# A change to a kernel

A Trainium2 kernel in raw Bass. Each change is traced through the code before it is run; then its result is given, and at the end why.

## The inputs

From the reference program:

~~~python
kernel_name = 'mk_early_fusion_d2_tok_img1024_r4_8a9f63'
~~~

The reference program's inputs, by name, type and shape:

~~~text
x: float32 [32, 3, 96, 96]
txt: float32 [32, 32, 256]
L0_tok_W: float32 [256, 768]
L0_tok_b: float32 [256]
L0_attn_Wq: float32 [256, 256]
L0_attn_bq: float32 [256]
L0_attn_Wk: float32 [256, 256]
L0_attn_bk: float32 [256]
L0_attn_Wv: float32 [256, 256]
L0_attn_bv: float32 [256]
L0_attn_Wo: float32 [256, 256]
L0_attn_bo: float32 [256]
L0_ffn_router_w: float32 [64, 256]
L0_ffn_e_bias: float32 [64]
L0_ffn_Wg: float32 [64, 256, 128]
L0_ffn_Wu: float32 [64, 256, 128]
L0_ffn_Wd: float32 [64, 128, 256]
L0_ffn_SWg: float32 [256, 256]
L0_ffn_SWu: float32 [256, 256]
L0_ffn_SWd: float32 [256, 256]
L1_attn_W_A: float32 [16, 256]
L1_attn_W_V: float32 [256, 256]
L1_attn_W_O: float32 [256, 256]
L1_attn_b_O: float32 [256]
L1_ffn_W1: float32 [8, 256, 1024]
L1_ffn_b1: float32 [8, 1024]
L1_ffn_W2: float32 [8, 1024, 256]
L1_ffn_b2: float32 [8, 256]
L1_ffn_Wr: float32 [256, 8]
L1_ffn_br: float32 [8]
~~~

## The kernel

This version passes the check below. Parts that the changes do not touch are left out, as marked.

~~~python
import concourse.bass as bass
from concourse import mybir
from contextlib import ExitStack
import numpy as np
P = 128
D = 256
DC = D // P
B = 32
NPATCH = 36
NTXT = 32
S = NPATCH + NTXT
T = B * S
NT = T // P
# ... lines 14 to 16 left out
HD = D // H
# ... lines 18 to 21 left out
E0, K0, I0 = 64, 8, 128
# ... lines 23 to 46 left out
AX = mybir.AxisListType
# ... lines 48 to 82 left out
def early_fusion(nc, a, out, upto=99):
    ctx = ExitStack()
    with ctx:
        k = {}
        def sb(name, shape, dt=fp32, stack=ctx):
            return stack.enter_context(nc.sbuf_tensor(name, shape, dt))
# ... lines 89 to 91 left out
        _, at = constants()
# ... lines 93 to 98 left out
        _, w2, b1, b2 = late_weights
# ... lines 100 to 117 left out
def sems(nc, k, prefix, names):
    made = [nc.alloc_semaphore(f"{prefix}_{n}") for n in names.split()]
    k["stage_sems"] += made
    return made
def ring_sems(nc, k, name, n):
    return sems(nc, k, name, " ".join(str(i) for i in range(n)))
# ... lines 124 to 127 left out
def embed_and_norm(nc, a, k):
# ... lines 129 to 133 left out
    with ExitStack() as st:
# ... lines 135 to 143 left out
        pt = st.enter_context(nc.psum_tensor("emb_pt", [P, 3, 512], fp32))
        pn = st.enter_context(nc.psum_tensor("emb_pn", [P, 3, 512], fp32))
        (consts_in, bias_in, attn_in, txt_in, sums, moved, txt_placed, turned, placed, stated, measured, eps_set, rooted, inverted,
         normed, turned_back, turn_moved) = sems(
# ... lines 148 to 156 left out
        ident = k["const"]("ident")
        with nc.Block() as block:
# ... lines 159 to 175 left out
            def _(act):
# ... lines 177 to 194 left out
                def move_turned(i):
                    for t in range(*BATCHES[i]):
                        act.wait_ge(turned_back, t + 1)
                        nc.scalar.activation(xT[:, :, t * P:(t + 1) * P],
                                             pn[:, t % 3, 0:D].rearrange("p (c n) -> p c n", c=DC),
                                             ACT.Copy).then_inc(turn_moved, 1)
# ... lines 201 to 258 left out
            def _(dve):
                for i in range(NB):
                    lo, hi = BATCHES[i]
                    for n in range(lo, hi + 2):
                        if n < hi:
                            dve.wait_ge(turned, n + 1)
                            nc.vector.tensor_copy(h[:, n, :], pt[:, n % 3, 0:D]).then_inc(placed, 1)
# ... lines 266 to 272 left out
                    nc.vector.reciprocal(rstd[:, lo:hi], std[:, lo:hi]).then_inc(inverted, 1)
                    dve.wait_ge(measured, hi)
                    dve.wait_ge(inverted, i + 1)
                    for t in range(lo, hi):
                        nc.vector.tensor_scalar(xn[:, t, :], h[:, t, :], mv[:, t, 0:1], rstd[:, t:t + 1],
                                                ALU.subtract, ALU.mult).then_inc(normed, 1)
def window_attention(nc, a, k, m, aT, wo):
    h, xT = k["h"], k["xT"]
    ident = k["const"]("ident")
# ... lines 282 to 284 left out
    with ExitStack() as st:
# ... lines 286 to 297 left out
        outs = sb("outs", [S, 2, P])
# ... lines 299 to 303 left out
        (block_copied, keys_spread, ones_set, scored, masked, turned, weighted, jobs_done, jobs_moved,
         peaked, shifted, exped, turn_moved, inverted, normalised, biased) = sems(
# ... lines 306 to 337 left out
        with nc.Block() as block:
# ... lines 339 to 346 left out
            def _(pool):
# ... lines 348 to 351 left out
                def add_bias(t):
                    nc.gpsimd.tensor_tensor(h[:, t, :], h[:, t, :], bo[:, :], ALU.add).then_inc(biased, 1)
                def body(blk, table):
                    for step in range(UNITS):
# ... lines 356 to 365 left out
                        nc.gpsimd.tensor_tensor(
                            kheads[:, step % 2, :, :],
                            kT[:, c, b * S:(b + 1) * S].unsqueeze(1).broadcast_to([P, HC, S]),
                            head_of, ALU.mult).then_inc(keys_spread, 1)
# ... lines 370 to 378 left out
            def _(pe):
# ... lines 380 to 388 left out
                def do_job(blk, n, job):
                    kind, which = job
                    pe.wait_ge(jobs_moved, job_count(blk, n))
                    if kind == "out":
                        unit = blk * UNITS + which - 4
                        pe.wait_ge(normalised, unit + 1)
                        nc.tensor.transpose(pjob[:, 0:S], outs[:, which % 2, :], ident[0:S, 0:S]).then_inc(jobs_done, 1)
# ... lines 396 to 453 left out
                for step in range(4):
                    pe.wait_ge(jobs_moved, done + step)
                    pe.wait_ge(normalised, n_units + step - 3)
                    nc.tensor.transpose(pjob[:, 0:S], outs[:, step % 2, :], ident[0:S, 0:S]).then_inc(jobs_done, 1)
# ... lines 458 to 463 left out
            def _(dve):
                def normalise(unit, slot):
                    dve.wait_ge(weighted, unit + 1)
                    out3 = pout[0:S, 0:HC * VW].rearrange("q (m v) -> q m v", v=VW)
                    nc.vector.reciprocal(invsum[:, slot, :], out3[:, :, HD]).then_inc(inverted, 1)
                    dve.wait_ge(inverted, unit + 1)
                    nc.vector.tensor_tensor(outs[:, slot, :].rearrange("q (m v) -> q m v", v=HD), out3[:, :, 0:HD],
                                            invsum[:, slot, :].unsqueeze(2).broadcast_to([S, HC, HD]),
                                            ALU.mult).then_inc(normalised, 1)
# ... lines 473 to 496 left out
            def _(act):
                scale = float(HD) ** -0.5
                def move_job(blk, n, job):
# ... lines 500 to 503 left out
                    elif kind == "v":
                        nc.scalar.activation(vals[:, which, :, 0:HD],
                                             pjob[0:S, 0:D].rearrange("s (m v) -> s m v", v=HD),
                                             ACT.Copy).then_inc(jobs_moved, 1)
# ... lines 508 to 521 left out
                def move_turned(unit, slot):
                    act.wait_ge(turned, unit + 1)
                    nc.scalar.activation(four(probsT[:, slot, :, :]),
                                         pturn[0:S, :, 0:4 * S].rearrange("q g (m n) -> q g m n", n=S),
                                         ACT.Copy).then_inc(turn_moved, 1)
# ... lines 527 to 557 left out
def places(k, st, name, E, K, n_slots):
    sb = lambda n, s, d=fp32: k["sb"](f"{name}_{n}", s, d, st)
    return dict(
        E=E, K=K, n_slots=n_slots, token="token" if K == K0 else "token_1",
        chosen=sb("chosen", [P, NT, E]),
        chosen_b=sb("chosen_b", [P, NT, E], bf16),
        before_b=sb("before_b", [P, P], bf16),
        ones_b=sb("ones_b", [P, P], bf16),
        iota_h=sb("iota_h", [P, SLOTS0], fp16),
        rank=sb("rank", [P, NT, E]),
        off=sb("off", [P, NT + 1, E]),
# ... lines 569 to 577 left out
def count_places_1(nc, dve, link, r, prank, ptotal, ranks_ready, totals_ready):
# ... lines 579 to 591 left out
    link(vt(r["rank"][:, :, :], prank.rearrange("p (t e) -> p t e", e=E1), by_tile, ALU.add))
    link(vt(r["rank"][:, :, :], r["rank"][:, :, :], r["base"][:, :].unsqueeze(1).broadcast_to([P, NT, E1]), ALU.add))
    link(vt(r["rank"][:, :, :], r["rank"][:, :, :], r["chosen"][:, :, :], ALU.mult))
    link(nc.vector.tensor_reduce(r["slot"][:, :, 0], r["rank"][:, :, :], AX.X, ALU.max))
# ... lines 596 to 600 left out
def one_hots_1(nc, dve, k, r, link, hot):
    vt = nc.vector.tensor_tensor
    iota = r["iota_h"]
    for lo, hi in HOT_PARTS:
# ... lines 605 to 609 left out
        vt(r["hi_hot"][:, lo:hi, :], r["hi_is"][:, lo:hi, :], wide(r["token_h"], SLOTS1), ALU.mult).then_inc(hot, 1)
# ... lines 611 to 617 left out
def count_places(nc, dve, link, r, pcount, ranks_ready, totals_ready, ranks_out):
    E, K = r["E"], r["K"]
    dve.wait_ge(ranks_ready, 1)
    for t0, n, ap in banks(pcount, E):
        last = nc.vector.tensor_copy(r["rank"][:, t0:t0 + n, :], ap)
    link(last)
    last_out = nc.vector.memset(r["off"][:, 0, :], 0.0)
# ... lines 625 to 627 left out
    for t0, n, ap in banks(pcount, E):
        for t in range(t0, t0 + n):
            link(nc.vector.tensor_tensor(r["off"][:, t + 1, :], r["off"][:, t, :], ap[:, t - t0, :], ALU.add))
    link(nc.vector.tensor_scalar(r["tiles_i"][:, :], r["off"][:, NT, :], float(P - 1), None, ALU.add))
# ... lines 632 to 635 left out
    link(nc.vector.tensor_scalar(r["base"][:, :], r["base"][:, :], float(P), 1.0, ALU.mult, ALU.add))
    link(nc.vector.tensor_tensor(r["rank"][:, :, :], r["rank"][:, :, :], r["off"][:, 0:NT, :], ALU.add))
    link(nc.vector.tensor_tensor(r["rank"][:, :, :], r["rank"][:, :, :],
                                 r["base"][:, :].unsqueeze(1).broadcast_to([P, NT, E]), ALU.add))
    link(nc.vector.tensor_tensor(r["rank"][:, :, :], r["rank"][:, :, :], r["chosen"][:, :, :], ALU.mult))
    for t in range(NT):
        last = nc.vector.max(r["slot8"][:, t, :], r["rank"][:, t, :])
# ... lines 643 to 649 left out
def tile_experts(nc, k, link, r, counted):
    E = r["E"]
# ... lines 652 to 656 left out
def turn_experts(nc, k, pe, r, prow, counted, row_turned):
    pe.wait_ge(counted, 1)
    for q in range(2):
        mm = nc.tensor.matmul(prow[:, q * P:(q + 1) * P], r["tile_expert"][:, q:q + 1], k["const"]("ident"),
# ... lines 661 to 668 left out
def attention_and_mixture_0(nc, a, k):
    with ExitStack() as st:
        sb = lambda n, s, d=fp32: k["sb"](f"m0_{n}", s, d, st)
        x_rows = nc.dram_tensor("m0_x_rows", (T, D), fp32).ap()
        y_rows = nc.dram_tensor("m0_y_rows", (SLOTS0 * P, D), fp32).ap()
        coef = sb("coef", [P, NT, E0])
        ids = sb("ids", [P, SLOTS0], u32)
        tile_expert_row = sb("tile_expert_row", [1, 2 * P], i32)
        r = places(k, st, "m0", E0, K0, SLOTS0)
        with ExitStack() as js:
            jb = lambda n, s, d=fp32: k["sb"](f"m0_{n}", s, d, js)
            m = dict(coef=coef, ids=ids, tile_expert_row=tile_expert_row, x_rows=x_rows,
                     router=jb("router", [P, DC, E0]), e_bias=jb("e_bias", [P, E0]),
                     up=jb("shared_up", [P, DC, 2 * D]), down=jb("shared_down", [P, DC, D]))
            m["routing_in"], = sems(nc, k, "m0j", "routing_in")
            aT = jb("aT", [P, DC, T])
            wo = jb("wo", [P, DC, D])
            window_attention(nc, a, k, m, aT, wo)
            join_and_route(nc, k, m, r, aT, wo)
# ... lines 688 to 694 stand in the diff
    coef, ids, tile_expert_row, x_rows = m["coef"], m["ids"], m["tile_expert_row"], m["x_rows"]
    router, e_bias, up, down = m["router"], m["e_bias"], m["up"], m["down"]
    routing_in = m["routing_in"]
    BATCHES = [(0, 2), (2, 6), (6, 10), (10, 14), (14, NT)]
    batch_of = {t: n for n, (lo, hi) in enumerate(BATCHES) for t in range(lo, hi)}
    with ExitStack() as rs:
# ... lines 701 to 704 left out
        biased = rb("biased", [P, NT, E0])
# ... lines 706 to 717 left out
        pup = rs.enter_context(nc.psum_tensor("m0_pup", [P, 2, 512], fp32))
# ... lines 719 to 723 left out
        (projected, added, stated, measured, eps_set, rooted, inverted, normed, turned, turn_moved, rows_out, logits, scored,
         chain, chosen_ready, set_up, ranks, ranks_out, totals, hot, hot_used, tabled, experts_counted, row_turned, up_done,
         far_ready, low_ready, up_moved, hid_ready, down_done, down_moved, shared_added) = sems(
            nc, k, "m0r", "projected added stated measured eps_set rooted inverted normed turned turn_moved rows_out logits "
            "scored chain chosen_ready set_up ranks ranks_out totals hot hot_used tabled experts_counted row_turned up_done "
            "far_ready low_ready up_moved hid_ready down_done down_moved shared_added")
        with nc.Block() as block:
            @block.sync
            def _(sp):
                for t in range(NT):
                    sp.wait_ge(normed, t + 1)
                    sp.dma_start(x_rows[t * P:(t + 1) * P, :], xn[:, t, :]).then_inc(rows_out, 16)
                sp.wait_ge(rows_out, NT * 16)
            @block.gpsimd
            def _(pool):
                nc.gpsimd.memset(eps[:, :], EPS).then_inc(eps_set, 1)
                nc.gpsimd.tensor_copy(r["before_b"][:, :], k["const"]("before")).then_inc(set_up, 1)
# ... lines 741 to 743 left out
                for t in range(NT):
# ... lines 745 to 747 left out
                    nc.gpsimd.tensor_tensor(hid[:, t % 2, :], gate_act[:, t % 2, :], up_sb[:, t % 2, :],
                                            ALU.mult).then_inc(hid_ready, 1)
# ... lines 750 to 757 left out
            def _(act):
                act.wait_ge(eps_set, 1)
                def score_bank(n):
                    t0, count, ap = list(banks(pcount, E0))[n]
                    act.wait_ge(logits, t0 + count)
                    nc.scalar.activation(score[:, t0:t0 + count, :], ap, ACT.Sigmoid).then_inc(scored, 1)
                for n, (lo, hi) in enumerate(BATCHES):
                    act.wait_ge(measured, hi)
                    nc.scalar.activation(std[:, lo:hi], mv[:, lo:hi, 1], ACT.Sqrt, bias=eps[:, 0:1]).then_inc(rooted, 1)
                    for t in range(lo, hi):
                        act.wait_ge(turned, t + 1)
                        nc.scalar.activation(xT[:, :, t * P:(t + 1) * P],
                                             pturn[:, t % 2, 0:D].rearrange("p (c n) -> p c n", c=DC),
                                             ACT.Copy).then_inc(turn_moved, 1)
                for n in range(3):
                    score_bank(n)
                def move_down(t):
# ... lines 775 to 777 left out
                    nc.scalar.activation(down_sb[:, t % 2, :], pdown[:, t % 2, 0:D], ACT.Copy).then_inc(down_moved, 1)
                for t in range(NT):
# ... lines 780 to 783 left out
                    nc.scalar.activation(up_sb[:, t % 2, :], pup[:, t % 2, D:2 * D], ACT.Copy).then_inc(up_moved, 1)
# ... lines 785 to 789 left out
            def _(pe):
                def project(t):
                    if t >= 2:
                        pe.wait_ge(added, t - 1)
# ... lines 794 to 796 left out
                    mm.then_inc(projected, 1)
# ... lines 798 to 804 left out
                def route(t):
# ... lines 806 to 810 left out
                    mm.then_inc(logits, 1)
# ... lines 812 to 837 left out
                pe.wait_ge(added, NT)
                RANKED = 9
                for t in range(NT):
# ... lines 841 to 849 left out
                    if t == RANKED:
                        pe.wait_ge(set_up, 3)
                        pe.wait_ge(chosen_ready, 1)
                        counts(r["before_b"][:, :]).then_inc(ranks, 1)
# ... lines 854 to 860 left out
            def _(dve):
                def add(t):
                    dve.wait_ge(projected, t + 1)
                    nc.vector.tensor_tensor(h[:, t, :], h[:, t, :], pproj[:, t % 2, 0:D], ALU.add).then_inc(added, 1)
                def state(t):
                    dve.wait_ge(added, t + 1)
                    nc.vector.bn_stats(stats[:, t, :], h[:, t, :]).then_inc(stated, 1)
                def measure(t):
                    dve.wait_ge(stated, t + 1)
                    nc.vector.bn_aggr(mv[:, t, :], stats[:, t, :]).then_inc(measured, 1)
                def normalise(n):
                    lo, hi = BATCHES[n]
                    dve.wait_ge(rooted, n + 1)
                    nc.vector.reciprocal(rstd[:, lo:hi], std[:, lo:hi]).then_inc(inverted, 1)
                    dve.wait_ge(measured, hi)
                    dve.wait_ge(inverted, n + 1)
                    for t in range(lo, hi):
                        nc.vector.tensor_scalar(xn[:, t, :], h[:, t, :], mv[:, t, 0:1], rstd[:, t:t + 1],
                                                ALU.subtract, ALU.mult).then_inc(normed, 1)
# ... lines 880 to 890 left out
                def link(ins):
                    done[0] += 1
                    ins.then_inc(chain, 1)
                    dve.wait_ge(chain, done[0])
# ... lines 895 to 928 left out
                nc.vector.tensor_scalar(r["chosen_b"][:, :, :], r["rank"][:, :, :], REPLACED, None, ALU.is_equal)\
                    .then_inc(chosen_ready, 1)
                link(nc.vector.tensor_scalar(r["chosen"][:, :, :], r["rank"][:, :, :], REPLACED, None, ALU.is_equal))
# ... lines 932 to 940 left out
def low_hots_0(nc, act, k, r, far, placed, far_ready, low_ready, hot_used):
    K = K0
    def distances(t, u):
        for kk in range(HOT_ACT):
            lo1 = r["lo"][:, t, kk:kk + 1] if isinstance(t, int) else r["lo"][:, bass.ds(t, 1), kk]
            ins = nc.scalar.activation(far[:, u, kk, :], r["iota_h"][:, 0:P], ACT.Abs, bias=lo1, scale=-1.0)
        ins.then_inc(far_ready, 1)
# ... lines 948 to 969 left out
def one_hots_0(nc, dve, k, r, hot, hot_used):
# ... lines 971 to 980 left out
    for kk in range(K0):
        pair(0, 0, kk)
    with dve.Fori(1, NT - HOT_BUFS + 1, HOT_BUFS) as n:
        for v in range(HOT_BUFS):
            t = n + v
            for kk in range(K0):
                dve.wait_ge(hot_used, (t - 1) * K0 + kk + 1)
                pair(t, (1 + v) % HOT_BUFS, kk)
def gather_table_0(nc, pe, r, ptable, hot, low_ready, hot_used, tabled):
    n_slots = r["n_slots"]
    def add(t, u, start, stop):
        pe.wait_ge(low_ready, t + 1)
        for kk in range(K0):
            pe.wait_ge(hot, t * K0 + kk + 1)
            mm = nc.tensor.matmul(ptable[:, 0:n_slots], r["lo_hot"][:, u, kk, :], r["hi_hot"][:, kk, :],
                                  start=start and kk == 0, stop=stop and kk == K0 - 1)
            mm.then_inc(tabled if stop and kk == K0 - 1 else hot_used, 1)
# ... lines 998 to 1003 left out
def expert_tiles_0(nc, a, k, ids, tile_expert_row, x_rows, y_rows, r, coef, wt):
    ident = k["const"]("ident")
# ... lines 1006 to 1011 left out
    with ExitStack() as es:
# ... lines 1013 to 1023 left out
        pup = es.enter_context(nc.psum_tensor("x0_pup", [P, 2, 512], fp32))
        pdown = es.enter_context(nc.psum_tensor("x0_pdown", [P, 2, 512], fp32))
        (indexed, gathers, turned, turn_moved, up_done, gated, hid_ready, down_done, down_moved, late_in, weighed) = sems(
# ... lines 1027 to 1030 left out
        with nc.Block() as block:
# ... lines 1032 to 1113 left out
            def _(act):
                def move_turned(first, j, s):
# ... lines 1116 to 1118 left out
                    nc.scalar.activation(xt[:, s, :], pturn[:, s % 2, 0:D], ACT.Copy).then_inc(turn_moved, 1)
# ... lines 1120 to 1124 left out
                def store_y(n, s):
                    act.wait_ge(down_moved, n * R + s + 1)
                    act.dma_start(y_rows[bass.ds((s * ROUNDS + n) * P, P), :], y[:, s, :]).then_inc(y_out[s], 16)
# ... lines 1128 to 1148 left out
            def _(dve):
                def multiply(early, j, s):
# ... lines 1151 to 1153 left out
                    nc.vector.tensor_tensor(hid[:, s, :], gate[:, s, :], pup[:, s % 2, P:2 * P], ALU.mult)\
# ... lines 1155 to 1161 left out
                def link(ins):
                    done[0] += 1
                    ins.then_inc(weighed, 1)
                    dve.wait_ge(weighed, done[0])
                def choice_part(t, part):
# ... lines 1167 to 1169 left out
                    if part == 0:
                        ins = nc.vector.tensor_tensor(same[:, :, :], r["rank"][:, t, :].unsqueeze(1).broadcast_to([P, K0, E0]),
                                                      r["slot8"][:, t, :].unsqueeze(2).broadcast_to([P, K0, E0]),
                                                      ALU.is_equal)
                    elif part == 1:
                        ins = nc.vector.tensor_tensor(same[:, :, :], same[:, :, :],
                                                      coef[:, t, :].unsqueeze(1).broadcast_to([P, K0, E0]), ALU.mult)
                    else:
                        ins = nc.vector.tensor_reduce(wt[:, t, :], same[:, :, :], AX.X, ALU.add)
                    ins.then_inc(weighed, 1)
# ... lines 1180 to 1182 left out
                link(nc.vector.tensor_reduce(wsum[:, :], coef[:, :, :], AX.X, ALU.add))
                link(nc.vector.tensor_scalar(wsum[:, :], wsum[:, :], 1e-20, None, ALU.add))
                link(nc.vector.reciprocal(wsum[:, :], wsum[:, :]))
                link(nc.vector.scalar_tensor_tensor(coef[:, :, :], coef[:, :, :], SCALE0,
                                                    wsum[:, :].unsqueeze(2).broadcast_to([P, NT, E0]),
                                                    ALU.mult, ALU.mult))
# ... lines 1189 to 1202 left out
                for n in range(2, 1 + UNROLL):
                    body(False, n)
                with dve.Fori(1 + UNROLL, ROUNDS - UNROLL + 1, UNROLL) as n:
                    for u in range(UNROLL):
                        body(False, n + u)
# ... lines 1208 to 1214 stand in the diff
    fwd = [k["const"]("fwd_re"), k["const"]("fwd_im")]
    inv = [k["const"]("inv_re"), k["const"]("inv_im")]
    GI = 4
    NG = B // GI
    GC = GI * S
    CP = 2 * S
    YR = 4
    def tiles_in(g):
        if not 0 <= g < NG:
            return []
        return list(range(0 if g == 0 else 2 * g + 1, 2 * g + 3))
    def tiles_out(g):
        if not 0 <= g < NG:
            return []
        return list(range(2 * g, NT if g == NG - 1 else 2 * g + 2))
    def pairs_out(g):
        ts = tiles_out(g)
        return [(ts[n] // 2, ts[n:n + 2]) for n in range(0, len(ts), 2)]
    STEPS = NG + 3
    turns, batches = [], []
    for i in range(STEPS):
        for kind, ts in (("in", tiles_in(i - 1)), ("out", tiles_out(i - 3))):
# ... lines 1237 to 1241 left out
    with ExitStack() as st:
        sb = lambda n, s, d=fp32: k["sb"](f"rl_{n}", s, d, st)
        idx = sb("idx", [P, NT * K0], u32)
        y = sb("y", [P, YR, K0, D])
# ... lines 1246 to 1256 left out
        x4 = sb("x4", [P, 3, D])
        pz = st.enter_context(nc.psum_tensor("rl_pz", [P, 512], fp32))
        po = st.enter_context(nc.psum_tensor("rl_po", [P, 512], fp32))
        pt = st.enter_context(nc.psum_tensor("rl_pt", [P, 512], fp32))
        pr = st.enter_context(nc.psum_tensor("rl_pr", [P, 2, D], fp32))
# ... lines 1262 to 1273 stand in the diff
        with nc.Block() as block:
            @block.sync
            def _(sp):
                for g in range(NG):
                    if g == NG - 4:
# ... lines 1279 to 1281 left out
                    for t in tiles_out(g):
                        sp.wait_ge(normed, turn_at["out", t] + 1)
                        sp.dma_start(x_rows[t * P:(t + 1) * P, :], xn[:, t, :]).then_inc(rows_out, 16)
                        sp.dma_start(k["h_rows_1"][t * P:(t + 1) * P, :], h[:, t, :]).then_inc(rows_out, 16)
                sp.wait_ge(rows_out, 2 * NT * 16)
                sp.wait_ge(weights_in, 64)
            @block.gpsimd
            def _(pool):
                nc.gpsimd.tensor_copy(idx[:, :], r["slot"][:, :, :].rearrange("p t k -> p (t k)")).then_inc(indexed, 1)
                nc.gpsimd.memset(eps[:, :], EPS).then_inc(set_up, 1)
                pool.wait_ge(indexed, 1)
                def add_bias(t):
                    pool.wait_ge(normed, turn_at["in", t] + 1)
                    nc.gpsimd.tensor_tensor(h[:, t, :], h[:, t, :], late["b_o"][:, :], ALU.add).then_inc(biased, 1)
# ... lines 1296 to 1302 stand in the diff
                                                     bass.IndirectOffsetOnAxis(ap=idx[:, n:n + 1], axis=0))\
                            .then_inc(y_in[t % YR], 16)
                    if t >= BEHIND:
                        add_bias(t - BEHIND)
                for t in range(NT - BEHIND, NT):
                    add_bias(t)
            @block.tensor
            def _(pe):
                def turn(kind, t):
                    n = turn_at[kind, t]
                    pe.wait_ge(normed, n + 1)
                    if n:
                        pe.wait_ge(turn_moved, n)
# ... lines 1316 to 1321 stand in the diff
                        pe.wait_ge(zf_moved, g)
                    for c in range(DC):
                        mm = nc.tensor.matmul(pz[0:H, 0:GC], late["w_a"][:, c, :], xT[:, c, g * GC:(g + 1) * GC],
                                              start=(c == 0), stop=(c == DC - 1))
                    mm.then_inc(z_done, 1)
# ... lines 1327 to 1343 left out
                def turn_mix(g):
                    pe.wait_ge(z_normed, g + 1)
                    for b in range(GI):
                        mm = nc.tensor.transpose(pz[0:S, b * H:(b + 1) * H], z[:, b, :], ident[0:H, 0:H])
                    mm.then_inc(z_turned, 1)
                def forward_mix(g):
                    pe.wait_ge(zt_moved, g + 1)
                    for part in range(2):
                        mm = nc.tensor.matmul(pz[0:NF, (1 + part) * GI * H:(2 + part) * GI * H], fwd[part],
                                              zt[:, :, :].rearrange("s b m -> s (b m)"), start=True, stop=True)
                    mm.then_inc(zf_done, 1)
                def invert(g, p):
                    j = g * 2 + p
                    pe.wait_ge(multiplied, (j + 1) * 2)
                    if j:
                        pe.wait_ge(out_moved, j)
# ... lines 1360 to 1365 left out
                    mm.then_inc(inverted, 1)
                def project(g, m, ts):
                    pe.wait_ge(out_moved, 2 * (g + 1))
                    if m:
                        pe.wait_ge(proj_added, m)
                    for s, t in enumerate(ts):
                        for c in range(DC):
# ... lines 1373 to 1390 stand in the diff
                        mm = nc.tensor.matmul(plog[:, t * E1:(t + 1) * E1], x4[:, t % 3, c * P:(c + 1) * P],
                                              late["wr"][:, c, :], start=(c == 0), stop=(c == DC - 1))
                    mm.then_inc(logits, 1)
# ... lines 1394 to 1432 stand in the diff
                    j = g * 2 + p
                    act.wait_ge(inverted, j + 1)
                    nc.scalar.activation(aT[:, :, j * CP:(j + 1) * CP], po[:, 0:DC * CP].rearrange("p (c n) -> p c n", c=DC),
                                         ACT.Copy).then_inc(out_moved, 1)
                def move_mix(g):
# ... lines 1438 to 1440 left out
                    nc.scalar.activation(z[:, :, :].rearrange("m b s -> m (b s)"), pz[0:H, 0:GC], ACT.Copy,
                                         scale=float(HD) ** -0.5).then_inc(z_moved, 1)
                def move_values(g, p):
# ... lines 1444 to 1446 left out
                    nc.scalar.activation(v[:, g % 2, 2 * p:2 * p + 2, :], pv[0:S, :, :], ACT.Copy).then_inc(v_moved, 1)
# ... lines 1448 to 1452 left out
                def normalise(kind, ts):
                    which = int(kind == "out")
                    act.wait_ge(scaled, batch_at[kind, ts[0]] + 1)
                    for t in ts:
                        nc.scalar.activation(xn[:, t, :], h[:, t, :], ACT.Identity, bias=shift[:, which, t:t + 1],
                                             scale=rstd[:, which, t:t + 1]).then_inc(normed, 1)
                def move_turned(kind, t):
                    act.wait_ge(turned, turn_at[kind, t] + 1)
                    if kind == "in":
                        nc.scalar.activation(xT[:, :, t * P:(t + 1) * P], pt[:, 0:D].rearrange("p (c n) -> p c n", c=DC),
                                             ACT.Copy).then_inc(turn_moved, 1)
                    else:
                        if t >= 3:
                            act.wait_ge(logits, t - 2)
                        nc.scalar.activation(x4[:, t % 3, :], pt[:, 0:D], ACT.Copy).then_inc(turn_moved, 1)
# ... lines 1468 to 1470 left out
                def move_mix_turned(g):
                    act.wait_ge(z_turned, g + 1)
                    nc.scalar.activation(zt[:, :, :].rearrange("s b m -> s (b m)"), pz[0:S, 0:GI * H], ACT.Copy)\
                        .then_inc(zt_moved, 1)
                def move_mix_forwarded(g):
                    act.wait_ge(zf_done, g + 1)
                    if g >= 2:
# ... lines 1478 to 1484 stand in the diff
                    ins, outs = tiles_in(g1), tiles_out(g3)
                    if ins:
                        root("in", ins)
                    if outs:
                        root("out", outs)
                    if ins:
                        normalise("in", ins)
                    for t in ins:
                        move_turned("in", t)
                    if outs:
                        normalise("out", outs)
                    if has1:
                        move_mix(g1)
                        move_values(g1, 0)
                    for t in outs:
                        move_turned("out", t)
                    if has1:
                        move_values(g1, 1)
                        exp(g1)
                    if has2:
                        move_out(g2, 0)
# ... lines 1506 to 1511 stand in the diff
            def _(dve):
                done = [0]
                def link(ins):
                    done[0] += 1
# ... lines 1516 to 1528 stand in the diff
                    nc.vector.bn_aggr(mv[:, which, t, :], stats[:, which, t, :])\
                        .then_inc(out_measured if which else in_measured, 1)
                def scale(kind, ts):
                    which, a, z = int(kind == "out"), ts[0], ts[-1] + 1
                    dve.wait_ge(rooted, batch_at[kind, a] + 1)
                    dve.wait_ge(out_measured if which else in_measured, z)
                    link(nc.vector.reciprocal(rstd[:, which, a:z], std[:, which, a:z]))
                    nc.vector.scalar_tensor_tensor(shift[:, which, a:z], mv[:, which, a:z, 0], -1.0, rstd[:, which, a:z],
                                                   ALU.mult, ALU.mult).then_inc(scaled, 1)
                def mix_shift(g):
                    dve.wait_ge(z_moved, g + 1)
# ... lines 1540 to 1542 left out
                def mix_norm(g):
# ... lines 1544 to 1546 left out
                    nc.vector.tensor_tensor(z[:, :, :], z[:, :, :], zsum[:, :].unsqueeze(2).broadcast_to([H, GI, S]),
                                            ALU.mult).then_inc(z_normed, 1)
                def add_projected(m, ts):
                    dve.wait_ge(projected, m + 1)
                    dve.wait_ge(biased, ts[-1] + 1)
                    nc.vector.tensor_tensor(h[:, ts[0]:ts[-1] + 1, :], h[:, ts[0]:ts[-1] + 1, :], pr[:, 0:len(ts), :],
                                            ALU.add).then_inc(proj_added, 1)
                def multiply(g, p):
                    j = g * 2 + p
                    s = j % 2
                    dve.wait_ge(zf_moved, g + 1)
                    if j >= 2:
                        dve.wait_ge(multiplied, (j - 1) * 2)
                        dve.wait_ge(inverted, j - 1)
                    for i, part, zpart in ((0, 0, 0), (2, 0, 1), (1, 1, 1), (3, 1, 0)):
# ... lines 1562 to 1564 left out
                        mm = nc.vector.tensor_tensor(term[:, s, i, :].rearrange("f (m n) -> f m n", n=HD),
                                                     pf[0:NF, n % 3, :].rearrange("f (m n) -> f m n", n=HD),
                                                     weights.unsqueeze(2).broadcast_to([NF, 2 * H, HD]), ALU.mult)
# ... lines 1568 to 1573 left out
                for i in range(STEPS):
                    g1, g2, g3 = i - 1, i - 2, i - 3
                    has1, has2 = 0 <= g1 < NG, 0 <= g2 < NG
                    outs, now = tiles_out(g3), tiles_in(i)
                    for m, ts in pairs_out(g3):
                        add_projected(m, ts)
                    for t in outs:
                        dve.wait_ge(proj_added, t // 2 + 1)
                        measure("out", t)
                    if has1:
                        scale("in", tiles_in(g1))
                    if has2:
                        multiply(g2, 0)
                    if outs:
                        scale("out", outs)
                    for t in now[:-1]:
                        combine(t)
                        measure("in", t)
                    if has1:
                        mix_shift(g1)
                    if has2:
                        multiply(g2, 1)
                    if has1:
                        mix_norm(g1)
                    for t in now[-1:]:
                        combine(t)
                        measure("in", t)
                dve.wait_ge(logits, NT)
                link(nc.vector.tensor_tensor(logit1[:, :, :], plog.rearrange("p (t e) -> p t e", e=E1),
                                             late["br"][:, :].unsqueeze(1).broadcast_to([P, NT, E1]), ALU.add))
def mixture_1(nc, a, k):
    h = k["h"]
    with ExitStack() as st:
        sb = lambda n, s, d=fp32: k["sb"](f"m1_{n}", s, d, st)
# ... lines 1608 to 1612 left out
        r["chosen"], r["rank"] = sb("chosen", [P, NT, E1]), sb("rank", [P, NT, E1])
        r["chosen_b"] = sb("chosen_b", [P, NT, E1], bf16)
# ... lines 1615 to 1626 left out
        with ExitStack() as rs:
# ... lines 1628 to 1637 left out
            (chain, shifted, exped, chosen_ready, set_up, carried, ranks, totals, hot, tabled, experts_counted,
             row_turned) = sems(nc, k, "m1r", "chain shifted exped chosen_ready set_up carried ranks totals hot tabled "
                                "experts_counted row_turned")
            with nc.Block() as block:
# ... lines 1642 to 1657 left out
                def _(pe):
                    pe.wait_ge(set_up, 2)
                    pe.wait_ge(chosen_ready, 1)
                    nc.tensor.matmul(ptotal, r["ones_b"][:, :], r["chosen_b"][:, :, :].rearrange("p t e -> p e t"),
                                     start=True, stop=True).then_inc(totals, 1)
                    nc.tensor.matmul(prank, r["rank_b"][:, :], r["chosen_b"][:, :, :].rearrange("p t e -> p (t e)"),
# ... lines 1664 to 1667 left out
                def _(dve):
                    done = [0]
                    def link(ins):
                        done[0] += 1
                        ins.then_inc(chain, 1)
                        dve.wait_ge(chain, done[0])
# ... lines 1674 to 1677 left out
                    link(vt(order[:, :, :], order[:, :, :],
                            k["const"]("down_from").unsqueeze(1).broadcast_to([P, NT, E1]), ALU.mult))
# ... lines 1680 to 1682 left out
                    vt(r["chosen_b"][:, :, :], order[:, :, :], wide(peak), ALU.is_equal).then_inc(chosen_ready, 1)
                    link(vt(r["chosen"][:, :, :], order[:, :, :], wide(peak), ALU.is_equal))
# ... lines 1685 to 1703 left out
def expert_tiles_1(nc, a, k, r, gate, ids, ids_out, tile_expert_row, x_rows, w1, w2, b1, b2):
    ident = k["const"]("ident")
# ... lines 1706 to 1709 left out
    HB = 4
    with ExitStack() as es:
# ... lines 1712 to 1722 left out
        pup = es.enter_context(nc.psum_tensor("x1_pup", [P, R, FC1 // HB, 512], fp32))
        pdown = es.enter_context(nc.psum_tensor("x1_pdown", [P, R, 512], fp32))
        (placed, gate_hot, gate_tabled, gate_moved, turned, turn_moved, up_done, hid_ready, down_done, down_moved,
         finished) = sems(nc, k, "x1", "placed gate_hot gate_tabled gate_moved turned turn_moved up_done hid_ready down_done down_moved finished")
# ... lines 1727 to 1733 left out
        with nc.Block() as block:
# ... lines 1735 to 1860 left out
            def _(act):
                def body(first, n):
                    for s in range(R):
# ... lines 1864 to 1867 left out
                        nc.scalar.activation(xt[:, s, :], pturn[:, s, 0:D], ACT.Copy).then_inc(turn_moved, 1)
# ... lines 1869 to 1871 left out
                        for f in range(FC1):
                            if f % HB == 0:
                                act.wait_ge(up_done, j * 2 + f // HB + 1)
                            ins = nc.scalar.activation(hid[:, s, f, :], pup[:, s, f // HB, (f % HB) * P:(f % HB + 1) * P],
                                                       ACT.Gelu, bias=b1[:, s, f:f + 1])
                            if f % HB == HB - 1:
                                ins.then_inc(hid_ready, 1)
                rounds(act, body)
            @block.vector
            def _(dve):
                def finish(j):
# ... lines 1883 to 1890 left out
                    nc.vector.scalar_tensor_tensor(y[:, s, :], y[:, s, :], gate_row[:, column(j):column(j) + 1], hr[:, s, :],
                                                   ALU.mult, ALU.add).then_inc(finished, 1)
# ... lines 1893 to 1896 left out
                for t in range(NT):
                    nc.vector.tensor_scalar(lo_gate[:, t, :], iota[:, 0:P], lo[:, t:t + 1], None, ALU.is_equal)
                    nc.vector.tensor_scalar(hi_gate[:, t, :], iota[:, 0:SLOTS1], hi[:, t:t + 1], gate[:, t:t + 1],
                                            ALU.is_equal, ALU.mult).then_inc(gate_hot, 1)
# ... lines 1901 to 1953 left out
~~~

## The check

Each version is built for the chip and then run in the instruction-level simulator with its race detector on. The run must end, and the outputs must be finite and agree with the reference within bounds. A version can fail by a data race, a semaphore race, a deadlock, NaN or inf, wrong values, a read of memory that it has not written, or a refusal by the build. The simulator fills memory that was never written with NaN and refuses most reads of bytes that still belong to an earlier tile. The race detector takes semaphore waits and drains, with what follows from them, as order. Queue order serves between TensorE's matmuls and transposes, except in the row-tile case below; on another engine it does not order a compute instruction's write after an earlier compute instruction's read, whatever the distance. It also counts as data races, when nothing orders them, two engines on one PSUM bank and 32-partition quadrant, reads included; two matmuls from different row tiles of one tiling mode into one bank and quadrant; and two Pool instructions in which different Q7 cores both read or both write the same 16 partitions, the cores being counted from each operand's start partition. A wait on an engine's compute instruction covers its earlier compute instructions. Most reads of SBUF or PSUM bytes last written under another tensor's name are refused, padding included.

## Change 1, to the kernel above

~~~diff
--- before.py
+++ after.py
@@ -688,7 +688,9 @@
         wt = sb("wt", [P, NT, K0])
         expert_tiles_0(nc, a, k, ids, tile_expert_row, x_rows, y_rows, r, coef, wt)
         clear_sems(nc, k)
-        roll_layer(nc, a, k, r, wt, y_rows)
+        scales = [x.rearrange("p t e -> p (t e)")[:, 0:K0 * P].rearrange("p (k n) -> p k n", n=P)
+                  for x in (r["rank"][:, :, :], r["chosen"][:, :, :], coef[:, :, :], r["off"][:, 0:NT, :])]
+        roll_layer(nc, a, k, r, wt, y_rows, scales)
 def join_and_route(nc, k, m, r, aT, wo):
     h, xn, xT = k["h"], k["xn"], k["xT"]
     ident = k["const"]("ident")
@@ -1208,7 +1210,7 @@
                 multiply(False, SLOTS0 - 1, R - 1)
                 move_down(False, SLOTS0 - 2, R - 2, ROUNDS - 1)
                 move_down(False, SLOTS0 - 1, R - 1, ROUNDS - 1)
-def roll_layer(nc, a, k, r, wt, y_rows):
+def roll_layer(nc, a, k, r, wt, y_rows, scales):
     h, xn, xT, late, logit1 = k["h"], k["xn"], k["xT"], k["late"], k["logit1"]
     x_rows = k["x_rows_1"]
     ident = k["const"]("ident")
@@ -1262,12 +1264,13 @@
         pv = st.enter_context(nc.psum_tensor("rl_pv", [P, 2, D], fp32))
         pf = st.enter_context(nc.psum_tensor("rl_pf", [P, 3, 512], fp32))
         plog = po[:, GC:GC + NT * E1]
+        pcomb = pt[:, D:2 * D]
         (indexed, set_up, added, in_measured, out_measured, rooted, scaled, normed, turned, turn_moved, z_done, z_moved,
          z_shifted, exped, z_normed, z_turned, zt_moved, zf_done, zf_moved, v_done, v_moved, forwarded, terms, multiplied,
-         inverted, out_moved, projected, proj_added, logits, rows_out, chain, biased) = sems(
+         inverted, out_moved, projected, proj_added, logits, rows_out, chain, biased, scales_ready, combined) = sems(
             nc, k, "rl", "indexed set_up added in_measured out_measured rooted scaled normed turned turn_moved z_done "
             "z_moved z_shifted exped z_normed z_turned zt_moved zf_done zf_moved v_done v_moved forwarded terms multiplied "
-            "inverted out_moved projected proj_added logits rows_out chain biased")
+            "inverted out_moved projected proj_added logits rows_out chain biased scales_ready combined")
         y_in = ring_sems(nc, k, "rl_y_in", YR)
         weights_in, = sems(nc, k, "rl", "weights_in")
         w1, w2, _, _ = k["late_weights"]
@@ -1296,7 +1299,7 @@
                 BEHIND = 7
                 for t in range(NT):
                     if t >= YR:
-                        pool.wait_ge(added, (t - YR + 1) * K0)
+                        pool.wait_ge(combined, t - YR + 1)
                     for kk in range(K0):
                         n = t * K0 + kk
                         nc.gpsimd.indirect_dma_start(y[:, t % YR, kk, :], None, y_rows,
@@ -1316,6 +1319,15 @@
                     for c in range(DC):
                         mm = nc.tensor.transpose(pt[:, c * P:(c + 1) * P], xn[:, t, c * P:(c + 1) * P], ident)
                     mm.then_inc(turned, 1)
+                def combine(t):
+                    pe.wait_ge(y_in[t % YR], (t // YR + 1) * K0 * 16)
+                    pe.wait_ge(scales_ready, t + 1)
+                    if t:
+                        pe.wait_ge(added, t)
+                    for kk in range(K0):
+                        mm = nc.tensor.matmul(pcomb, scales[t % 4][:, kk, :], y[:, t % YR, kk, :],
+                                              start=(kk == 0), stop=(kk == K0 - 1))
+                    mm.then_inc(combined, 1)
                 def mix_logits(g):
                     pe.wait_ge(turn_moved, turn_at["in", tiles_in(g)[-1]] + 1)
                     if g:
@@ -1373,18 +1385,6 @@
                             mm = nc.tensor.matmul(pr[:, s, :], aT[:, c, t * P:(t + 1) * P], late["w_o"][:, c, :],
                                                   start=(c == 0), stop=(c == DC - 1))
                     mm.then_inc(projected, 1)
-                def fill(g, n):
-                    if 0 < g <= NG:
-                        pe.wait_ge(zf_moved, g)
-                    for _ in range(n):
-                        nc.tensor.matmul(pz[:, :], r["before_b"][:, :], filler, start=True, stop=True)
-                def fill_mid(g, n):
-                    if not 0 <= g < NG:
-                        return fill(g, n)
-                    pe.wait_ge(z_moved, g + 1)
-                    for _ in range(n):
-                        nc.tensor.matmul(pz[:, :], r["before_b"][:, :], filler, start=True, stop=True)
-                filler = r["chosen_b"][:, :, :].rearrange("p t e -> p (t e)")[:, 0:512]
                 def choose(t):
                     pe.wait_ge(turn_moved, turn_at["out", t] + 1)
                     for c in range(DC):
@@ -1394,39 +1394,37 @@
                 for i in range(STEPS):
                     g1, g2, g3 = i - 1, i - 2, i - 3
                     has1, has2 = 0 <= g1 < NG, 0 <= g2 < NG
-                    outs = tiles_out(g3)
+                    outs, now = tiles_out(g3), tiles_in(i)
                     if has2:
                         forward(g2, 0, 0)
                         forward(g2, 0, 1)
                         forward(g2, 1, 0)
                     for t in tiles_in(g1):
                         turn("in", t)
-                        fill(g1, 1)
                     if has1:
-                        fill(g1, 1)
                         mix_logits(g1)
                         values(g1, 0)
                     if has2:
                         forward(g2, 1, 1)
                     for t in outs:
                         turn("out", t)
-                        fill_mid(g1, 1)
                     if has1:
                         values(g1, 1)
                     for t in outs:
                         choose(t)
-                    fill_mid(g1, 2)
                     if has2:
                         invert(g2, 0)
                     if has1:
-                        fill_mid(g1, 2)
                         turn_mix(g1)
                         forward_mix(g1)
+                    for t in now[:-1]:
+                        combine(t)
                     if has2:
                         invert(g2, 1)
-                        fill(g1 + 1, 2)
                     for m, ts in pairs_out(g2):
                         project(g2, m, ts)
+                    for t in now[-1:]:
+                        combine(t)
             @block.scalar
             def _(act):
                 def move_out(g, p):
@@ -1478,7 +1476,15 @@
                         act.wait_ge(terms, (g - 1) * 8)
                     nc.scalar.activation(zf[:, g % 2, :, :, :].rearrange("f r b m -> f (r b m)"), pz[0:NF, GI * H:3 * GI * H],
                                          ACT.Copy).then_inc(zf_moved, 1)
+                def spread_weights(t):
+                    if t >= 4:
+                        act.wait_ge(combined, t - 3)
+                    for kk in range(K0):
+                        ins = nc.scalar.activation(scales[t % 4][:, kk, :], ident, ACT.Copy, scale=wt[:, t, kk:kk + 1])
+                    ins.then_inc(scales_ready, 1)
                 act.wait_ge(set_up, 1)
+                for t in tiles_in(0):
+                    spread_weights(t)
                 for i in range(STEPS):
                     g1, g2, g3 = i - 1, i - 2, i - 3
                     has1, has2 = 0 <= g1 < NG, 0 <= g2 < NG
@@ -1506,6 +1512,8 @@
                     if has1:
                         move_mix_turned(g1)
                         move_mix_forwarded(g1)
+                    for t in tiles_in(i + 1):
+                        spread_weights(t)
                     if has2:
                         move_out(g2, 1)
             @block.vector
@@ -1516,13 +1524,9 @@
                     ins.then_inc(chain, 1)
                     dve.wait_ge(chain, done[0])
                 def combine(t):
-                    dve.wait_ge(y_in[t % YR], (t // YR + 1) * K0 * 16)
-                    for kk in range(K0):
-                        if kk:
-                            dve.wait_ge(added, t * K0 + kk)
-                        nc.vector.scalar_tensor_tensor(h[:, t, :], y[:, t % YR, kk, :], wt[:, t, kk:kk + 1], h[:, t, :],
-                                                       ALU.mult, ALU.add).then_inc(added, 1)
-                    dve.wait_ge(added, (t + 1) * K0)
+                    dve.wait_ge(combined, t + 1)
+                    nc.vector.tensor_tensor(h[:, t, :], h[:, t, :], pcomb, ALU.add).then_inc(added, 1)
+                    dve.wait_ge(added, t + 1)
                 def measure(kind, t):
                     which = int(kind == "out")
                     link(nc.vector.bn_stats(stats[:, which, t, :], h[:, t, :]))
~~~

### Trace

1. Inventory, in the diff's order.
 - Line 688: builds `scales`, four [P, 8, 128] fp32 views over `r["rank"]`, `r["chosen"]`, `coef` and `r["off"]`, and passes them on.
 - Line 1208: `roll_layer` gains the parameter `scales`.
 - Line 1262: `pcomb = pt[:, D:2 * D]`, columns 256:512 of bank `rl_pt`; new semaphores `scales_ready` and `combined`.
 - Line 1296: the pool's slot-reuse wait moves from `added` to `combined`.
 - Line 1316: PE `combine(t)`, eight matmuls into `pcomb`.
 - Line 1373: removes `fill`, `fill_mid` and `filler`, with their waits on `zf_moved` and `z_moved`.
 - Line 1394: PE loop drops the fills and places `combine` for `now[:-1]` and `now[-1:]`.
 - Lines 1478 and 1506: ACT `spread_weights`, before the loop and near the end of each step.
 - Line 1516: DVE `combine` becomes one add from `pcomb`, with `added` counting once per tile.

2. Sizes of `scales`. NT = 2176 / 128 = 17 and E0 = 64, so a tensor has 1088 elements per partition; `0:K0 * P` takes 1024. `off` is [P, 18, 64], and its slice `0:NT` is contiguous. All four views fit their tensors. In the printed code, `roll_layer` reads `r["slot"]` and `wt`, not these four, so their old contents appear to be dead there. The new code writes and reads them under the original tensor names.

3. Are the new operands legal? `scales[t % 4][:, kk, :]` is a 128 by 128 stationary operand in SBUF, `y[:, t % YR, kk, :]` is 256 moving columns, and the output is 256 fp32 columns in one bank. The ACT copy takes `ident` with a [P, 1] pointer scale. The Trainium skill's ScalarE page on activation LUTs allows scale as a per-partition pointer operand. DVE reads only one tensor from PSUM. The arithmetic is diag(wt) times y summed over kk, then added to h, which matches the old sum.

4. Step 0, with `tiles_in(0)` = [0, 1, 2]. ACT passes `set_up` and spreads 0, 1, 2, bringing `scales_ready` to 3. PE `combine(0)` waits for `y_in[0]` ≥ 128 and `scales_ready` ≥ 1, then `combined` = 1. DVE adds, `added` = 1. PE `combine(1)` waits for `added` ≥ 1, and `combine(2)` waits for `added` ≥ 2. DVE has the same order, 0, 1, then 2. At the end of its step ACT runs `tiles_in(1)` = [3, 4]; tile 4 waits for `combined` ≥ 1, which is met. Step 0 completes with `combined` = 3 and `added` = 3.

5. Does reusing slots of `y` or `scales` race? Pool's gather for t = 4 waits for `combined` ≥ 1, and `combined` rides on the last matmul that reads slot 0. PE waited for the full `y_in[0]` = 128 before that matmul, so the next increments on that semaphore are ordered after the wait. ACT's rewrite of `scales[0]` for t = 4 has the same wait. Both are closed by `mm.then_inc(combined, 1)`.

6. Can bank `rl_pt` be touched by two engines at once? Users are PE (turns and combine), ACT (`move_turned`) and DVE (`pcomb`). Before any combine in a step, `mix_logits` has waited for `turn_moved` up to the last "in" turn and `choose` for each "out" turn, so the ACT reads are over. Before the next step's turns, `pe.wait_ge(normed, n + 1)` depends on ACT's `normalise`, which waits for `scaled`; DVE issues that after waiting for `added` on those tiles. The second combine of a step waits for `added` ≥ t. The bank sharing is ordered.

7. Removed waits. `fill` waited for `zf_moved` ≥ g, and `mix_logits` keeps `pe.wait_ge(zf_moved, g)`. `fill_mid` waited for `z_moved` ≥ g + 1; the next write to `pz` is `turn_mix`, behind `z_normed` ≥ g + 1, which follows DVE's `mix_shift` wait on `z_moved`. Nothing is exposed by the removal.

8. Does the new PE position of combine agree with the DVE order? Take i = 1: g1 = 0, has1 true, has2 false, outs empty, now = [3, 4].
 - PE order: `turn("in", 0..2)`, `mix_logits(0)`, `values(0, 0)`, `values(0, 1)`, `turn_mix(0)`, `forward_mix(0)`, `combine(3)`, then `combine(4)`.
 - DVE order, from the unchanged loop: `scale("in", [0, 1, 2])`, `combine(3)`, `measure("in", 3)`, `mix_shift(0)`, `mix_norm(0)`, then `combine(4)`.

9. The waits at that point. PE in `turn_mix(0)`: `pe.wait_ge(z_normed, g + 1)`, needing 1. The printed increment of `z_normed` is the tensor_tensor at the end of DVE's `mix_norm`. DVE reaches `mix_norm(0)` only after `combine(3)`, whose first line is now `dve.wait_ge(combined, t + 1)`, needing 4. `combined` stands at 3, and its only increment is at the end of PE's `combine`. PE issues `combine(3)` only after `turn_mix(0)` and `forward_mix(0)`. Each wait stands before the instruction that would release the other.

10. Could something else supply either count? `combined` is a new name with one `then_inc`. `z_normed` is raised once per group, so it is 0 before `mix_norm(0)`. In the old code DVE's combine waited on `y_in`, fed by the pool's gathers, so DVE reached `mix_norm` without PE. The left-out lines 1540–1542 and 1544–1546 lie inside `mix_shift` and `mix_norm`, which DVE does not reach. The left-out ACT lines cannot raise DVE's `combined`. The waits block their own queues, so later instructions on them cannot overtake.

11. Remaining places. ACT at i = 1 waits in `move_mix_turned(0)` on `z_turned`, which PE never raises. Pool stops at t = 7, which needs `combined` ≥ 4. Both are consequences of the cycle.

12. Weighing. Sizes, operands, slot reuse and bank sharing close on named lines. The cycle of step 9 arises at i = 1 on every schedule: PE holds for `z_normed` ≥ 1 and DVE holds for `combined` ≥ 4. Step 0 shows no fault before it. The forecast is a hang in `roll_layer` at its second step.

Verdict before the run: it deadlocks (chance of passing: 3 in 100).

### Result

The version deadlocked.

~~~text
DeadlockException: Deadlock detected!
simulate(): machine quiescent with 44 timeline(s) still parked — deadlock:
  core 0 I-13161: parked on SemWait { wait: SyncWait { sync_type: semaphore, id: 107, ant_name: Some("rl_normed"), wait_mode: sem_ge_imm, wait_value: Some(8), wait_reg: None }, receive_overhead_ns: 0 }
  core 0 I-13395: parked on SemWait { wait: SyncWait { sync_type: semaphore, id: 133, ant_name: Some("rl_combined"), wait_mode: sem_ge_imm, wait_value: Some(4), wait_reg: None }, receive_overhead_ns: 8 }
  core 0 I-13735: parked on SemWait { wait: SyncWait { sync_type: semaphore, id: 114, ant_name: Some("rl_z_normed"), wait_mode: sem_ge_imm, wait_value: Some(1), wait_reg: None }, receive_overhead_ns: 29 }
  core 0 I-14591: parked on SemWait { wait: SyncWait { sync_type: semaphore, id: 112, ant_name: Some("rl_z_shifted"), wait_mode: sem_ge_imm, wait_value: Some(1), wait_reg: None }, receive_overhead_ns: 8 }
[cut]
~~~

## Trying a fix

Step 9 found this cycle. `rl_z_normed` ≥ 1 is PE in `turn_mix(0)`; the printed `rl_combined` ≥ 4 is Pool's at t = 7, and DVE's line is likely cut off. `combine(now[:-1])` must precede `turn_mix` on PE, matching DVE's order.

~~~diff
--- before.py
+++ after.py
@@ -1415,9 +1415,9 @@
                     if has2:
                         invert(g2, 0)
+                    for t in now[:-1]:
+                        combine(t)
                     if has1:
                         turn_mix(g1)
                         forward_mix(g1)
-                    for t in now[:-1]:
-                        combine(t)
                     if has2:
                         invert(g2, 1)
~~~

`combine(3)` now needs only gathers, `scales_ready` and `added` from before `mix_shift(0)`, so DVE can reach `mix_norm(0)`. `mix_logits` and `choose` still precede it, so ACT has finished with `rl_pt`; the last tile still comes after `mix_norm`. ACT's spreads in step i need `combined` up to 2i + 1, reached in step i - 1. The remaining risk is a race or wrong sum in later steps, which the hang hid, or a left-out wait. Chance of passing: 88 in 100.

The patched version passed the check.

The pass confirms that the cycle is gone and shows no later race or wrong sum; the patched version was not run on a chip. The patch cures the fault and keeps the whole change. It gives up no order that could have run: with DVE's order as it stands, `mix_norm` follows these combines, so `turn_mix` and `forward_mix` could never run ahead of them. The forecast's "needs only gathers" leaves out PE's queue: `mix_logits` and `values`, with their waits, also stand before `combine(3)`. Its "reached in step i - 1" does not hold for i = 0, where the one count that tile 4 needs comes from `combine(0)` in step 0 itself.

## Why change 1 failed

The rule comes from the code: a count must not be awaited on one queue ahead of the instruction that lets the other engine raise it. Before the change, DVE's `combine` waited for the gathers and its own `added`, so PE's place for it did not exist.

A chip would hang too: an unsatisfiable set of waits is among the causes that the Trainium skill's page on debugging hangs lists. Not run on a chip.

The trace in hindsight. The forecast was right, and steps 8 and 9 decided it.

Step 11 is false in "ACT at i = 1 waits in `move_mix_turned(0)` on `z_turned`". `exp(g1)` comes earlier in ACT's order, and the message shows a park on `rl_z_shifted` ≥ 1, so ACT likely stops there. The body of `exp` is left out, so the step rested on unseen lines.

Step 10 is false in "so DVE reached `mix_norm` without PE". `mix_shift` waits for `z_moved`, which follows PE's `mix_logits`; the old `combine` itself needed no PE.

The result bears out that step 0 completes. The patched version keeps the slot reuse and the shared bank of steps 5 and 6, so the check does not object to them.

To carry over. When work moves from one engine to another and leaves a wait behind, write both engines' issue orders for the first step in which the moved work meets another wait between the two, and check that the waits on the two queues do not each stand ahead of the instruction that releases the other.
